# A change to a kernel

A Trainium2 kernel in raw Bass. Each change is traced through the code before it is run; then its result is given, and at the end why.

## The inputs

From the reference program:

~~~python
kernel_name = 'mk_conv_attn_hybrid_d2_conv_nchw128_r2_78ef41'
_drawn_inputs = setup_inputs
def setup_inputs(seed: int=0):
    np.random.seed(seed)
    _w = jnp.asarray
    def _rec_inputs():
        import jax
        import jax.numpy as jnp
        _gk = jax.random.key(seed)
        x = -0.0005207 + 1.001 * jax.random.normal(jax.random.fold_in(_gk, 1), (4, 64, 32, 32), jnp.float32)
        return x
    x = _rec_inputs()
    def _L0_conv_setup():
        import jax, jax.numpy as jnp
        import numpy as np
        B, C, H, W = (4, 64, 32, 32)
        MEDIA_C = 32
        key = jax.random.key(seed)
        ks = jax.random.split(key, 5)
        return {'x': jax.random.normal(ks[0], (B, C, H, W), dtype=jnp.float32), 'wq': jax.random.normal(ks[1], (MEDIA_C, C), dtype=jnp.float32) * (1.0 / np.sqrt(C)), 'wk': jax.random.normal(ks[2], (MEDIA_C, C), dtype=jnp.float32) * (1.0 / np.sqrt(C)), 'wv': jax.random.normal(ks[3], (MEDIA_C, C), dtype=jnp.float32) * (1.0 / np.sqrt(C)), 'wo': jax.random.normal(ks[4], (C, MEDIA_C), dtype=jnp.float32) * (1.0 / np.sqrt(MEDIA_C))}
    _L0_conv_all = _L0_conv_setup()
    _L0_conv_in = {k: v for k, v in _L0_conv_all.items() if k in ('wq', 'wk', 'wv', 'wo')}
    del _L0_conv_all
    def _L1_attn_setup():
        import jax, jax.numpy as jnp
        import numpy as np
        key = jax.random.key(seed)
        inputs = jax.random.normal(key, (4, 2048, 64), dtype=jnp.float32)
        return {'inputs': inputs}
    _L1_attn_all = _L1_attn_setup()
    _L1_attn_in = {k: v for k, v in _L1_attn_all.items() if k in ()}
    del _L1_attn_all
    def _L1_ffn_setup():
        import jax, jax.numpy as jnp
        import numpy as np
        B, N, D, C, E, K = (8, 4096, 64, 64, 8, 2)
        key = jax.random.key(seed)
        k0, k1, k2 = jax.random.split(key, 3)
        x = jax.random.normal(k0, (B, N, D), dtype=jnp.float32)
        router_w = jax.random.normal(k1, (D, E), dtype=jnp.float32) * 0.05
        router_b = jnp.zeros((E,), dtype=jnp.float32)
        expert_w = jax.random.normal(k2, (E, D, C), dtype=jnp.float32) * (1.0 / np.sqrt(D))
        expert_b = jnp.zeros((E, C), dtype=jnp.float32)
        return {'x': x, 'router_w': router_w, 'router_b': router_b, 'expert_w': expert_w, 'expert_b': expert_b}
    _L1_ffn_all = _L1_ffn_setup()
    _L1_ffn_in = {k: v for k, v in _L1_ffn_all.items() if k in ('router_w', 'router_b', 'expert_w', 'expert_b')}
    del _L1_ffn_all
    return {'x': x, 'L0_conv_wq': _L0_conv_in['wq'], 'L0_conv_wk': _L0_conv_in['wk'], 'L0_conv_wv': _L0_conv_in['wv'], 'L0_conv_wo': _L0_conv_in['wo'], 'L1_ffn_router_w': _L1_ffn_in['router_w'], 'L1_ffn_router_b': _L1_ffn_in['router_b'], 'L1_ffn_expert_w': _L1_ffn_in['expert_w'], 'L1_ffn_expert_b': _L1_ffn_in['expert_b']}
def setup_inputs(seed=0):
    import zlib
    import numpy as np
    out = dict(_drawn_inputs(seed))
    spreads = {'L1_ffn_router_b': (0.0, 0.1), 'L1_ffn_expert_b': (0.0, 0.274)}
    factors = {}
    for name, (base, spread) in spreads.items():
        noise = np.random.default_rng([zlib.crc32(name.encode()), seed]).standard_normal(out[name].shape)
        drawn = base * np.exp(spread * noise) if base else spread * noise
        out[name] = jnp.asarray(drawn.astype(out[name].dtype))
    for name, factor in factors.items():
        out[name] = (out[name] * factor).astype(out[name].dtype)
    return out
~~~

## The kernel

This version passes the check below. Parts that the changes do not touch are left out, as marked.

~~~python
from contextlib import ExitStack
import concourse.bass as bass
from concourse import mybir
ALU = mybir.AluOpType
ACT = mybir.ActivationFunctionType
AX = mybir.AxisListType
F32 = mybir.dt.float32
F32R = mybir.dt.float32r
F16 = mybir.dt.float16
P = 128
B, C, N, M, E = 4, 64, 1024, 32, 8
CHUNK = 512
T = N // P
EPS = 1e-5
ONE = M
ROW = 3 * M
# ... lines 17 to 22 stand in the diff
BODY = []
LAST = []
for j in range(T):
    BODY += [f"s{j}"] + [f"mx{i}" for i in MX_AT[j]] + {6: ["yT-"], 7: ["mrow"]}.get(j, [])
# ... lines 27 to 37 stand in the diff
    return ([n for n, b in uses if b == buf] or [None])[-1]
def col(tile):
    return (tile % 2) * CHUNK + (tile // 2) * P
def build(nc, x, wq, wk, wv, wo, rw, rb, ew, eb, out):
    ctx = ExitStack()
    with ctx:
        def sb(name, shape, dt=F32):
            return ctx.enter_context(nc.sbuf_tensor(name, shape, dt))
        def sem(name):
            return ctx.enter_context(nc.semaphore(name))
        ident = sb("ident", [P, P])
# ... lines 49 to 61 left out
        e1 = sb("e1", [P, E * C], F32R)
        e2 = sb("e2", [P, E * C], F32R)
# ... lines 64 to 67 left out
        eb_blk = sb("eb_blk", [T * E, T, C])
# ... lines 69 to 72 left out
        kst = sb("kst", [P, N], F32R)
# ... lines 74 to 95 left out
        tok2 = sb("tok2", [P, T, C])
        odiv = sb("odiv", [P, T, C])
        stats2 = sb("stats2", [P, T, 6])
        sm2 = sb("sm2", [P, 7, T])
        cen2 = sb("cen2", [P, T, C])
        wdup = sb("wdup", [P, T, 2, C])
        wst = sb("wst", [P, N], F32R)
# ... lines 103 to 106 left out
        cand2 = sb("cand2", [P, T, E])
        landing = sb("landing", [P, 1])
        pick1 = sb("pick1", [P, T, E])
        pick2 = sb("pick2", [P, T, E])
# ... lines 111 to 119 stand in the diff
        y = sb("y", [P, T, C])
        ob = sb("ob", [P, CHUNK])
        ring = ctx.enter_context(nc.psum_tensor("ring", [P, RING, 2, CHUNK], F32))
        acc1 = ctx.enter_context(nc.psum_tensor("acc1", [P, CHUNK], F32))
        acc2 = ctx.enter_context(nc.psum_tensor("acc2", [P, CHUNK], F32))
        s_fill = sem("ring_filled")
# ... lines 126 to 131 left out
        s_x = [sem(f"x_loaded{b}") for b in range(B)]
# ... lines 133 to 147 left out
        s_mrow = sem("maxrow_ready")
# ... lines 149 to 168 left out
        s_oT = sem("att2_read")
        s_t2 = sem("rinv2_ready")
        s_tk2 = sem("tok2_ready")
        s_ln2 = sem("ln2_step")
# ... lines 173 to 178 stand in the diff
        s_lg1 = sem("logits_first_part")
        s_lg = sem("logits_ready")
        s_top = sem("top2_step")
        s_gap = sem("logit_gap_ready")
        s_eg = sem("gap_exp_ready")
        s_gate = sem("gates_ready")
        s_gT = sem("gates_turned")
        s_gt = sem("gates_transposed")
        s_gb = sem("expert_bias_summed")
        s_gbs = sem("ybias_ready")
# ... lines 189 to 195 stand in the diff
        s_ob_free = sem("ob_free")
# ... lines 197 to 203 stand in the diff
        RELEASE.update({f"e{g}": (s_prod, T // 2, T // 2 + g + 1) for g in range(T // 2)})
        NEXT = {"q+", "k+", "vx+", "mrow", "po"} | {f"mx{i}" for i in range(T)} | {f"st{j}" for j in range(T)}
        def release(name, part, i):
            s, per, at = RELEASE[name]
            image = i + (part == "body" and name in NEXT) - (name == "yT-")
            return s, image * per + at
        def place(part, name, i):
            uses = {"first": FIRST, "body": BODY, "last": LAST}[part]
            idx = use(uses, name)
            k = uses[idx][1]
            before = last_use(uses[:idx], k)
            if part == "first":
                return k, idx, (before, "first", 0) if before else None
            if part == "body":
                before = (before, "body", i) if before else (last_use(BODY, k), "body", i - 1)
                return k, len(FIRST) + i * len(BODY) + idx, before
            before = (before, "last", B - 1) if before else (last_use(BODY, k), "body", B - 2)
            return k, len(FIRST) + (B - 1) * len(BODY) + idx, before
        class Steps:
            def __init__(self, engine, s, per_image, b):
                self.engine, self.s, self.per, self.base, self.n = engine, s, per_image, b * per_image, 0
            def then(self, instruction):
                self.n += 1
                instruction.then_inc(self.s, 1)
                self.engine.wait_ge(self.s, self.base + self.n)
            def end(self):
                assert self.n == self.per, (self.n, self.per)
        block = ctx.enter_context(nc.Block())
        @block.sync
        def _(sp):
# ... lines 234 to 243 left out
            for h in range(2):
                sp.dma_start(e_in[h * C:(h + 1) * C, :, :], ew.rearrange("e d c -> d e c")).then_inc(s_ew, 16)
                sp.dma_start(r_in[h * C:(h + 1) * C, :], rw).then_inc(s_ew, 16)
            sp.dma_start(rb_all[:, :], rb.rearrange("(a e) -> a e", a=1).to_broadcast([P, E])).then_inc(s_ew, 16)
            for t in range(T):
                sp.dma_start(eb_in[t * E:(t + 1) * E, :], eb).then_inc(s_ew, 16)
            for b in range(2, B):
                load_x(b)
            def store(b, image):
                sp.wait_ge(s_ob, b + 2)
                for h in range(2):
                    sp.dma_start(image[:, h * CHUNK:(h + 1) * CHUNK], ob[h * C:(h + 1) * C, :]).then_inc(s_out, 16)
                sp.wait_ge(s_out, 2 * 16 * (b + 1))
                sp.sem_inc(s_ob_free, 1)
            flat = out.rearrange("b c h w -> (b c) (h w)")
# ... lines 259 to 265 stand in the diff
            pool.memset(ident[:, :], 0.0).then_inc(s_pool, 1)
            pool.wait_ge(s_pool, 1)
            pool.affine_select(out=ident[:, :], in_=ident[:, :], compare_op=ALU.not_equal, fill=1.0, base=0,
# ... lines 269 to 273 left out
            pool.memset(minus_half[:, :], -0.5).then_inc(s_half, T // 2)
            pool.memset(y[:, :, :], 0.0).then_inc(s_y, 1)
            pool.memset(gate[:, T:2 * T, :], 0.0).then_inc(s_gbs, 1)
            pool.memset(xin[:, B, :], 0.0).then_inc(s_prod, T // 2)
            for e in range(E):
                last = pool.memset(ramp[:, :, e:e + 1], float(E - e))
# ... lines 280 to 286 left out
            def rstd(b, s_ve, s_rs, sm):
                pool.wait_ge(s_ve, b + 1)
                pool.tensor_tensor(sm[:, 3, :], sm[:, 2, :], minus_half[:, :], ALU.pow).then_inc(s_rs, 1)
            def split_x(b, slot):
                pool.wait_ge(s_xr, b + 1)
                first = xst[C:P, :]
                pool.tensor_tensor(first, slot, first.bitcast(F32), ALU.subtract).then_inc(s_xs, 1)
                pool.wait_ge(s_xs, b + 1)
            def split_qk(b):
                pool.wait_ge(s_qf, b)
                first = qst[M:2 * M, :]
                pool.tensor_tensor(first, qk_f[M:2 * M, :], first.bitcast(F32), ALU.subtract).then_inc(s_qks, 1)
                pool.wait_ge(s_qks, 2 * b + 1)
                pool.wait_ge(s_kf, b)
                first = kst[2 * M:3 * M, :]
                pool.tensor_tensor(first, qk_f[2 * M:3 * M, :], first.bitcast(F32), ALU.subtract).then_inc(s_qks, 1)
                pool.wait_ge(s_qks, 2 * b + 2)
# ... lines 304 to 317 stand in the diff
            pool.wait_ge(s_rs1, 1)
            split_qk(1)
            with pool.Fori(0, B - 1) as i:
                pool.wait_ge(s_y, i + 1)
                split_x(i + 2, xin[C:P, bass.ds(i + 2, 1), :].rearrange("p a n -> p (a n)"))
                rstd(i, s_ve2, s_rs2, sm2)
                rstd(i + 1, s_ve1, s_rs1, sm1)
                tree = Steps(pool, s_tree, 2 * (T // 2) + 1, i)
                sum_pair(i, 0, tree)
# ... lines 327 to 339 stand in the diff
                k, _, before = place(part, name, i)
                if before:
                    pe.wait_ge(*release(*before))
                return ring[:, k]
            def flat(buf):
                return buf.rearrange("p a n -> p (a n)")
            def project_qk(part, i, b, which, name):
# ... lines 347 to 349 left out
                for h in range(2):
                    rows = xst[:, h * CHUNK:(h + 1) * CHUNK]
                    pe.matmul(buf[0:ROW, h, :], w1[:, which].rearrange("p r m -> p (r m)"), rows, start=True, stop=False)
                    mm = pe.matmul(buf[0:ROW, h, :], w2[:, which].rearrange("p r m -> p (r m)"), rows, start=False, stop=True)
                mm.then_inc(s_fill, 1)
            def project_v(part, i, name):
                buf = take(part, name, i)
                for tile in range(T):
# ... lines 358 to 360 left out
                    mm = pe.matmul(buf[:, tile // 4, o:o + M + C], toks, vx2[:, :], start=False, stop=True)
                mm.then_inc(s_fill, 1)
            def max_scores(part, i, b, tile):
# ... lines 364 to 366 left out
                for h in range(2):
                    mm = pe.matmul(buf[:, h, :], kst[0:ROW, col(tile):col(tile) + P], qst[0:ROW, h * CHUNK:(h + 1) * CHUNK],
                                   start=True, stop=True)
                mm.then_inc(s_fill, 1)
            def max_row(part, i, b):
                buf = take(part, "mrow", i)
                pe.wait_ge(s_nm, 2 * (b + 1))
                for tile in range(T):
                    c = col(tile)
                    mm = pe.matmul(flat(buf)[0:ROW + 2, c:c + P], nmax[:, tile, :], ident_r[:, :], start=True, stop=True)
# ... lines 377 to 385 stand in the diff
            def weigh(acc, stationary, prob, j, s_p, s_sum, b):
                pe.wait_ge(s_p, T * b + j + 1)
                for h in range(2):
                    mm = pe.matmul(acc[h * C:(h + 1) * C, :], stationary[:, j, :], prob[:, j % 2, h * CHUNK:(h + 1) * CHUNK],
                                   start=(j == 0), stop=(j == T - 1))
                if j == T - 1:
                    mm.then_inc(s_sum, 1)
            def project_out(part, i, b):
                buf = take(part, "po", i)
                pe.wait_ge(s_agg, b + 1)
                for t in range(4):
                    o = (t % 2) * 2 * (C + 1)
                    mm = pe.matmul(buf[:, t // 2, o:o + 2 * (C + 1)], agg[:, t * P:(t + 1) * P],
                                   wo_blk[:, :, :].rearrange("p h c -> p (h c)"), start=True, stop=True)
                mm.then_inc(s_fill, 1)
            def u_transposed(b):
# ... lines 402 to 404 left out
                for which, bank in enumerate((acc1, acc2)):
                    for tile in range(T):
                        c = col(tile)
                        mm = pe.transpose(bank[:, :].bitcast(F16)[:, c:c + P],
                                          uhl[:, tile, which:which + 2, :].rearrange("p a c -> p (a c)"), ident_h[:, :])
                    mm.then_inc(s_uT, 1)
            def scores2(part, i, b, j):
# ... lines 412 to 415 left out
                for h in range(2):
                    pe.matmul(buf[:, h, :], z, zst[:, h * CHUNK:(h + 1) * CHUNK], start=True, stop=False)
                    mm = pe.matmul(buf[:, h, :], z, zsw[:, h * CHUNK:(h + 1) * CHUNK], start=False, stop=True)
                mm.then_inc(s_fill, 1)
            y_flat = y[:, :, :].rearrange("p t c -> p (t c)")
            def back_transposed(part, i, name, src, s_src, value):
                buf = take(part, name, i)
                pe.wait_ge(s_src, value)
                for t in range(4):
                    mm = pe.transpose(buf[:, 0, t * P:(t + 1) * P], src[:, t * P:(t + 1) * P], ident[:, :])
                mm.then_inc(s_fill, 1)
            def att2_transposed(b):
                pe.wait_ge(s_att2, b + 1)
# ... lines 429 to 444 stand in the diff
                                   start=True, stop=True)
                mm.then_inc(s_fill, 1)
            def experts(part, i, b, g):
                buf = take(part, f"e{g}", i)
                for h in range(2):
                    toks = wst[:, col(2 * g + h):col(2 * g + h) + P]
                    pe.matmul(buf[:, h, :], toks, e1[:, :], start=True, stop=False)
                    mm = pe.matmul(buf[:, h, :], toks, e2[:, :], start=False, stop=True)
                mm.then_inc(s_fill, 1)
            def gates_transposed(b):
                pe.wait_ge(s_oT, b + 1)
                pe.wait_ge(s_gate, b + 1)
                pe.transpose(acc2[:, 0:P], gate[:, :, :].rearrange("p t e -> p (t e)"), ident[:, :]).then_inc(s_gT, 1)
            def expert_bias(b):
                pe.wait_ge(s_gt, b + 1)
                pe.matmul(acc2[:, :], gate_t[:, :], eb_blk[:, :, :].rearrange("p t c -> p (t c)"),
                          start=True, stop=True).then_inc(s_gb, 1)
# ... lines 462 to 473 left out
                max_scores("first", 0, 0, tile)
# ... lines 475 to 489 left out
            with pe.Fori(0, B - 1) as i:
                for j in range(T):
                    scores2("body", i, i, j)
                    for tile in MX_AT[j]:
                        max_scores("body", i, i + 1, tile)
                    if j == 7:
                        max_row("body", i, i + 1)
                    if j:
                        weigh(acc2, u, prob2, j - 1, s_p2, s_av2, i)
                    if j == 6:
                        back_transposed("body", i, "yT-", y_flat, s_y, i + 1)
                scores1("body", i, i + 1, 0)
                weigh(acc2, u, prob2, T - 1, s_p2, s_av2, i)
                for j in range(1, T):
# ... lines 504 to 526 stand in the diff
                if j:
                    weigh(acc2, u, prob2, j - 1, s_p2, s_av2, b)
                if j == 6:
# ... lines 530 to 545 stand in the diff
                k, n, _ = place(part, name, i)
                act.wait_ge(s_fill, n + 1)
                return ring[:, k]
            def flat(buf):
                return buf.rearrange("p a n -> p (a n)")
            def round_x(slot):
                act.activation(xst[:, :], slot, ACT.Copy).then_inc(s_xr, 1)
            def round_q(part, i, name):
                act.activation(qst[0:ROW, :], flat(filled(part, name, i))[0:ROW, :], ACT.Copy).then_inc(s_qr, 1)
            def round_k(part, i, name):
                act.activation(kst[0:ROW, :], flat(filled(part, name, i))[0:ROW, :], ACT.Copy).then_inc(s_kr, 1)
            def keep_whole(part, i, name, rows, s):
                buf = filled(part, name, i)
                act.activation(qk_f[rows, :], flat(buf)[rows, :], ACT.Copy).then_inc(s, 1)
            def values(part, i, b, name):
                buf = filled(part, name, i)
                b4 = buf[:, :, 0:4 * (M + C)].rearrange("p a (t c) -> p a t c", c=M + C)
                act.activation(val[:, :, 0:M].rearrange("p (a t) c -> p a t c", a=2), b4[:, :, :, 0:M],
                               ACT.Copy).then_inc(s_vx, 1)
                act.wait_ge(s_tk1, b)
                act.activation(xt[:, :, :].rearrange("p (a t) c -> p a t c", a=2), b4[:, :, :, M:M + C],
# ... lines 567 to 574 stand in the diff
                act.activation(prob2[:, j % 2, :], flat(filled(part, f"s{j}", i)), ACT.Exp, bias=shift[:, :],
                               accum_out=rsum2[:, j:j + 1]).then_inc(s_p2, 1)
            def copy_sums(dst, src, s_sum, b, s_ready):
                act.wait_ge(s_sum, b + 1)
                act.activation(dst, src, ACT.Copy).then_inc(s_ready, 1)
            def copy_high(b):
                act.wait_ge(s_un, b + 1)
                act.activation(uhl[:, :, 2, :], u[:, :, :], ACT.Copy).then_inc(s_uh, 1)
# ... lines 583 to 590 stand in the diff
            def copy_gates(b):
                act.wait_ge(s_gT, b + 1)
                act.activation(gate_t[:, :], acc2[0:T * E, 0:P], ACT.Copy).then_inc(s_gt, 1)
            def result(part, name, i, image):
                buf = filled(part, name, i)
                act.wait_ge(s_ob_free, image + 1)
                act.activation(ob[:, :], buf[:, 0, :], ACT.Copy).then_inc(s_ob, 1)
# ... lines 598 to 600 left out
            for r in range(3):
                act.activation(w1[:, :, r, :], buf[:, 0, 0:2 * M].rearrange("p (a m) -> p a m", a=2), ACT.Copy).then_inc(s_wr1, 1)
# ... lines 603 to 619 left out
            values("first", 0, 1, "vx+")
            copy_high(0)
            stack_swapped(0)
            for b in range(2, B):
                act.wait_ge(s_x[b], 32)
            with act.Fori(0, B - 1) as i:
                for j in range(T - 1):
# ... lines 627 to 643 stand in the diff
                copy_gates(i)
                keep_whole("body", i, "k+", slice(2 * M, 3 * M), s_kf)
                values("body", i, i + 2, "vx+")
                copy_sums(ybias[:, :, :].rearrange("p t c -> p (t c)"), acc2[:, :], s_gb, i, s_gbs)
                copy_high(i + 1)
                stack_swapped(i + 1)
            b = B - 1
            for j in range(T):
                exp2("last", b, j)
# ... lines 653 to 663 stand in the diff
                k, n, _ = place(part, name, i)
                dve.wait_ge(s_fill, n + 1)
                return ring[:, k]
            def flat(buf):
                return buf.rearrange("p a n -> p (a n)")
            def wide(a, n):
                return a.unsqueeze(2).to_broadcast([P, T, n])
            def split_x(b, slot):
                dve.wait_ge(s_xr, b + 1)
                lo = xst[C:P, :]
                dve.tensor_tensor(lo, slot, lo.bitcast(F32), ALU.subtract).then_inc(s_xs, 1)
            def split_q(part, i, b):
                buf = filled(part, "q", i)
                dve.wait_ge(s_qr, b + 1)
                lo = qst[M:2 * M, :]
                dve.tensor_tensor(lo, flat(buf)[M:2 * M, :], lo.bitcast(F32), ALU.subtract).then_inc(s_qks, 1)
            def split_k(part, i, b):
                buf = filled(part, "k", i)
                dve.wait_ge(s_kr, b + 1)
                lo = kst[2 * M:3 * M, :]
                dve.tensor_tensor(lo, flat(buf)[2 * M:3 * M, :], lo.bitcast(F32), ALU.subtract).then_inc(s_qks, 1)
            def row_max(part, i, tile):
                dve.tensor_reduce(rowmax[:, tile:tile + 1], flat(filled(part, f"mx{tile}", i)), AX.X, ALU.max).then_inc(s_mx, 1)
            def negate_max(b):
                dve.wait_ge(s_mx, T * (b + 1))
                hi = nmax[:, :, ROW:ROW + 1]
                rm = rowmax[:, :].unsqueeze(2)
                dve.tensor_scalar(hi, rm, -1.0, None, ALU.mult).then_inc(s_nm, 1)
# ... lines 692 to 697 stand in the diff
                r4 = rinv1[:, :].rearrange("p (a t) -> p a t", a=2).unsqueeze(3)
                dve.reciprocal(r4, po[:, :, :, C:C + 1]).then_inc(s_t1, 1)
                dve.wait_ge(s_t1, b + 1)
                dve.tensor_tensor(tdiv[:, :, :].rearrange("p (a t) c -> p a t c", a=2), po[:, :, :, 0:C],
                                  r4.to_broadcast([P, 2, 4, C]), ALU.mult).then_inc(s_po, 1)
                dve.wait_ge(s_po, b + 1)
                dve.wait_ge(s_vx, 2 * b + 2)
                dve.tensor_tensor(tok1[:, :, :], tdiv[:, :, :], xt[:, :, :], ALU.add).then_inc(s_tk1, 1)
            def norm_stats(tok, s_tok, stats, sm, cen, s_ln, s_ve, s_cen, b):
                dve.wait_ge(s_tok, b + 1)
                ln = Steps(dve, s_ln, 3, b)
                for tile in range(T):
                    last = dve.bn_stats(stats[:, tile, :], tok[:, tile, :])
# ... lines 711 to 722 left out
            def normalize1(b):
                dve.wait_ge(s_cen1, b + 1)
                dve.wait_ge(s_rs1, b + 1)
                dve.tensor_tensor(u[:, :, :], cen1[:, :, :], wide(sm1[:, 3, :], C), ALU.mult).then_inc(s_un, 1)
                dve.wait_ge(s_un, b + 1)
                dve.tensor_copy(uhl[:, :, 0, :], u[:, :, :]).then_inc(s_uh1, 1)
                dve.wait_ge(s_uh1, b + 1)
                dve.tensor_tensor(uhl[:, :, 1, :], u[:, :, :], uhl[:, :, 0, :], ALU.subtract).then_inc(s_u, 1)
            def stack_u(b):
                dve.wait_ge(s_uT, 2 * b + 1)
                dve.tensor_copy(zst[:, :], acc1[:, :].bitcast(F16)).then_inc(s_z, 1)
            def tokens2(b):
                dve.wait_ge(s_p2, T * (b + 1))
                dve.reciprocal(rinv2[:, :], rsum2[:, :]).then_inc(s_t2, 1)
                dve.wait_ge(s_t2, b + 1)
                dve.wait_ge(s_o, b + 1)
                dve.tensor_tensor(odiv[:, :, :], acc2[:, :].rearrange("p (t c) -> p t c", c=C), wide(rinv2[:, :], C),
# ... lines 740 to 755 stand in the diff
                dve.tensor_tensor(lg_1[:, :, :], parts[:, :, 0, :],
                                  rb_all[:, :].unsqueeze(1).to_broadcast([P, T, E]), ALU.add).then_inc(s_lg1, 1)
                dve.wait_ge(s_lg1, b + 1)
                dve.tensor_tensor(lg[:, :, :], parts[:, :, 1, :], lg_1[:, :, :], ALU.add).then_inc(s_lg, 1)
                dve.wait_ge(s_lg, b + 1)
                top = Steps(dve, s_top, 9, b)
                dve.tensor_copy(landing[:, :], lg[:, 0, 0:1])
                for tile in range(T):
                    last = dve.max(top8[:, tile, :], lg[:, tile, :])
                top.then(last)
                dve.tensor_tensor(gm[:, 2, :], top8[:, :, 1], top8[:, :, 0], ALU.subtract).then_inc(s_gap, 1)
# ... lines 767 to 781 left out
                dve.tensor_tensor(pick2[:, :, :], pick2[:, :, :], wide(gm[:, 6, :], E), ALU.mult)
                top.then(dve.tensor_tensor(pick1[:, :, :], pick1[:, :, :], wide(gm[:, 5, :], E), ALU.mult))
                top.end()
                dve.tensor_tensor(gate[:, 0:T, :], pick1[:, :, :], pick2[:, :, :], ALU.add).then_inc(s_gate, 1)
            def weigh_experts(part, i, b, g):
                buf = filled(part, f"e{g}", i)
# ... lines 788 to 796 stand in the diff
            dve.memset(qst[ROW:ROW + 2, :].bitcast(F32), 1.0)
            dve.memset(shift[:, :], -SHIFT).then_inc(s_shift, 1)
            split_x(0, xin[C:P, 0, :])
            buf = filled("first", "w3", 0)
            dve.wait_ge(s_wr1, 4)
            dve.tensor_tensor(w2[:, :, :, :], buf[:, 0, 0:2 * M].rearrange("p (a m) -> p a m", a=2).unsqueeze(2)
                              .to_broadcast([P, 2, 3, M]), w1[:, :, :, :].bitcast(F32), ALU.subtract).then_inc(s_wts, 1)
            dve.memset(vx2[:, M:M + C].bitcast(F32), 0.0)
            dve.tensor_tensor(vx2[:, 0:M], buf[:, 0, 2 * M:3 * M], vx1[:, 0:M].bitcast(F32), ALU.subtract).then_inc(s_wts, 1)
# ... lines 806 to 810 left out
            dve.tensor_copy(ident_h[:, :], ident[:, :])
            split_q("first", 0, 0)
            split_k("first", 0, 0)
# ... lines 814 to 819 stand in the diff
            dve.tensor_tensor(r12[:, 1, :], r_in[:, :], r12[:, 0, :].bitcast(F32), ALU.subtract).then_inc(s_es, 1)
            dve.wait_ge(s_const, 5)
            dve.tensor_tensor(eb_blk[:, :, :], eb_in[:, :].unsqueeze(1).to_broadcast([T * E, T, C]),
                              tile_mask[:, :].unsqueeze(2).to_broadcast([T * E, T, C]), ALU.mult).then_inc(s_es, 1)
            tokens1("first", 0, 0)
            norm_stats(tok1, s_tk1, stats1, sm1, cen1, s_ln1, s_ve1, s_cen1, 0)
            normalize1(0)
            stack_u(0)
            with dve.Fori(0, B - 1) as i:
# ... lines 829 to 865 stand in the diff
    import numpy as _np
    import concourse.bacc as _bacc
    from concourse import mybir as _mybir
# ... lines 869 to 875 left out
    shape = inputs["x"].shape
# ... lines 877 to 879 left out
~~~

## The check

Each version is built for the chip and then run in the instruction-level simulator with its race detector on. The run must end, and the outputs must be finite and agree with the reference within bounds. A version can fail by a data race, a semaphore race, a deadlock, NaN or inf, wrong values, a read of memory that it has not written, or a refusal by the build. The simulator fills memory that was never written with NaN and refuses most reads of bytes that still belong to an earlier tile.

## Change 1, to the kernel above

~~~diff
--- before.py
+++ after.py
@@ -17,6 +17,10 @@
 ROOT_C = float(C) ** 0.5
 SHIFT = float(C) / 2
 RING = 3
+WHOLE = [(0, T)]
+HALVES = [(0, T // 2), (T // 2, T)]
+ON_POOL = [0, 2]
+SUM_ORDER = [1, 0, 3, 2]
 MX_AT = [[], [0, 1], [2, 3], [4], [5], [6], [7], []]
 FIRST = (["w3", "wo", "q", "k", "vx"] + [f"mx{i}" for i in range(T)] + ["mrow"] + [f"st{j}" for j in range(T)]
          + ["q+", "k+", "po", "vx+"])
@@ -27,11 +31,14 @@
     LAST += [f"s{j}"] + ["yT-"] * (j == 6)
 for j in range(T):
     BODY += [f"st{j}"] + {5: ["wT"], 7: ["rt"]}.get(j, [])
-BODY = [(name, (n + 2) % RING) for n, name in enumerate(BODY)]
-BODY += [("q+", 0), ("k+", 1), ("po", 2), ("e0", 0), ("vx+", 2), ("e1", 1), ("e2", 0), ("e3", 1)]
-LAST += ["wT", "rt", "e0", "e1", "e2", "e3", "yT"]
-LAST = [(name, (n + 2) % RING) for n, name in enumerate(LAST)]
+BODY = [(name, n % RING) for n, name in enumerate(BODY)]
+BODY += [("q+", 1), ("k+", 2), ("po", 0), ("e0", 1), ("e1", 0), ("vx+", 2), ("e3", 2), ("e2", 1)]
+LAST += ["wT2", "rt", "e0", "e1", "e2", "e3"]
+LAST = [(name, n % RING) for n, name in enumerate(LAST)]
 FIRST = [(name, n % RING) for n, name in enumerate(FIRST)]
+def chunks(a, piece):
+    lo, hi = piece
+    return a.rearrange("p (h n) -> p h n", h=2)[:, :, lo // 2 * P:hi // 2 * P]
 def use(uses, name):
     return [n for n, _ in uses].index(name)
 def last_use(uses, buf):
@@ -111,9 +118,9 @@
         gm = sb("gm", [P, 7, T])
         gate = sb("gate", [P, 2 * T, E])
         gate_t = sb("gate_t", [T * E, P])
-        prod = sb("prod", [P, T // 2, 2, E, C])
-        half = sb("half", [P, 2, E // 2, C])
-        quart = sb("quart", [P, 2, E // 4, C])
+        prod = sb("prod", [P, T // 2, E, 2, C])
+        half = sb("half", [P, E // 2, 2, C])
+        quart = sb("quart", [P, E // 4, 2, C])
         ysum = sb("ysum", [P, T, C])
         ybias = sb("ybias", [P, T, C])
         yres = sb("yres", [P, T, C])
@@ -173,6 +180,7 @@
         s_ve2 = sem("var2_ready")
         s_cen2 = sem("centered2_ready")
         s_rs2 = sem("rstd2_ready")
+        s_wT = sem("w_transposed")
         s_w = sem("w_ready")
         s_wr = sem("w_rounded")
         s_ws = sem("w_split")
@@ -189,7 +197,8 @@
         s_prod = sem("prods_ready")
         s_half = sem("prods_used")
         s_tree = sem("tree_step")
-        s_tail = sem("tail_step")
+        s_tail = sem("last_experts_summed")
+        s_yT = sem("last_y_turned")
         s_y = sem("y_ready")
         s_ob = sem("out_ready")
         s_out = sem("out_stored")
@@ -197,7 +206,7 @@
         RELEASE = {"w3": (s_wts, 3, 3), "wo": (s_wblk, 2, 2), "q": (s_qks, 2, 1), "k": (s_qks, 2, 2), "vx": (s_vx, 2, 2),
                    "q+": (s_qf, 1, 1), "k+": (s_kf, 1, 1), "vx+": (s_vx, 2, 4),
                    "mrow": (s_mrow, 2, 2), "po": (s_po, 1, 1),
-                   "wT": (s_ws, 1, 1), "rt": (s_lg, 1, 1), "yT": (s_ob, 1, 2), "yT-": (s_ob, 1, 2)}
+                   "wT": (s_ws, 1, 1), "wT2": (s_ws, 1, 2), "rt": (s_lg, 1, 1), "yT-": (s_ob, 1, 2)}
         RELEASE.update({f"mx{i}": (s_mx, T, i + 1) for i in range(T)})
         RELEASE.update({f"st{j}": (s_p1, T, j + 1) for j in range(T)})
         RELEASE.update({f"s{j}": (s_p2, T, j + 1) for j in range(T)})
@@ -259,7 +268,12 @@
             sp.sem_inc(s_ob_free, 2)
             with sp.Fori(0, B - 1) as i:
                 store(i, flat[bass.ds(i * C, C), :])
-            store(B - 1, flat[(B - 1) * C:B * C, :])
+            for half_sum in range(2):
+                sp.wait_ge(s_ob, B + 1 + half_sum)
+                lo, hi = half_sum * CHUNK // 2, (half_sum + 1) * CHUNK // 2
+                for h in range(2):
+                    sp.dma_start(flat[(B - 1) * C:B * C, h * CHUNK + lo:h * CHUNK + hi], ob[h * C:(h + 1) * C, lo:hi]).then_inc(s_out, 16)
+            sp.wait_ge(s_out, 2 * 16 * (B + 1))
         @block.gpsimd
         def _(pool):
             pool.memset(wo4[:, :, :], 0.0).then_inc(s_const, 1)
@@ -304,14 +318,14 @@
             def sum_pair(b, g, tree):
                 pool.wait_ge(s_prod, (T // 2) * (b + 1) + g + 1)
                 p = prod[:, g]
-                pool.tensor_tensor(half[:, :, :, :], p[:, :, 0:4, :], p[:, :, 4:8, :], ALU.add).then_inc(s_half, 1)
+                pool.tensor_tensor(half[:, :, :, :], p[:, 0:E // 2], p[:, E // 2:E], ALU.add).then_inc(s_half, 1)
                 pool.wait_ge(s_half, (T // 2) * (b + 1) + g + 1)
-                tree.then(pool.tensor_tensor(quart[:, :, :, :], half[:, :, 0:2, :], half[:, :, 2:4, :], ALU.add))
-                tree.then(pool.tensor_tensor(ysum[:, 2 * g:2 * g + 2, :], quart[:, :, 0, :], quart[:, :, 1, :], ALU.add))
-            def residual(b, tiles, tree):
-                tree.then(pool.tensor_tensor(yres[:, 0:tiles, :], ysum[:, 0:tiles, :], tok2[:, 0:tiles, :], ALU.add))
+                tree.then(pool.tensor_tensor(quart[:, :, :, :], half[:, 0:E // 4], half[:, E // 4:E // 2], ALU.add))
+                tree.then(pool.tensor_tensor(ysum[:, 2 * g:2 * g + 2, :], quart[:, 0], quart[:, 1], ALU.add))
+            def residual(b, tree):
+                tree.then(pool.tensor_tensor(yres[:, :, :], ysum[:, :, :], tok2[:, :, :], ALU.add))
                 pool.wait_ge(s_gbs, b + 2)
-                pool.tensor_tensor(y[:, 0:tiles, :], yres[:, 0:tiles, :], ybias[:, 0:tiles, :], ALU.add).then_inc(s_y, 1)
+                pool.tensor_tensor(y[:, :, :], yres[:, :, :], ybias[:, :, :], ALU.add).then_inc(s_y, 1)
             pool.wait_ge(s_const, 5)
             split_x(1, xin[C:P, 1, :])
             rstd(0, s_ve1, s_rs1, sm1)
@@ -327,13 +341,18 @@
                 split_qk(i + 2)
                 for g in range(1, T // 2):
                     sum_pair(i, g, tree)
-                residual(i, T, tree)
+                residual(i, tree)
                 tree.end()
-            rstd(B - 1, s_ve2, s_rs2, sm2)
-            tree = Steps(pool, s_tree, 2 * (T // 2) + 1, B - 1)
-            for g in range(T // 4):
-                sum_pair(B - 1, g, tree)
-            residual(B - 1, T // 2, tree)
+            b = B - 1
+            rstd(b, s_ve2, s_rs2, sm2)
+            for n, g in enumerate(ON_POOL):
+                pool.wait_ge(s_prod, (T // 2) * (b + 1) + g + 1)
+                pool.tensor_tensor(half[:, :, :, :], prod[:, g, 0:E // 2], prod[:, g, E // 2:E], ALU.add).then_inc(s_half, 1)
+                pool.wait_ge(s_half, (T // 2) * (b + 1) + n + 1)
+                pool.tensor_tensor(quart[:, :, :, :], half[:, 0:E // 4], half[:, E // 4:E // 2], ALU.add).then_inc(s_tree, 1)
+                pool.wait_ge(s_tree, b * (2 * (T // 2) + 1) + n + 1)
+                pool.tensor_tensor(ysum[:, 2 * g:2 * g + 2, :], quart[:, 0], quart[:, 1], ALU.add).then_inc(s_tail, 1)
+                pool.wait_ge(s_tail, n + 1)
         @block.tensor
         def _(pe):
             def take(part, name, i):
@@ -377,9 +396,9 @@
                 mm.then_inc(s_fill, 1)
             def scores1(part, i, b, j):
                 buf = take(part, f"st{j}", i)
+                if j == 0:
+                    pe.wait_ge(s_mrow, 2 * (b + 1))
                 for h in range(2):
-                    if j == 0:
-                        pe.wait_ge(s_mrow, 2 * b + h + 1)
                     mm = pe.matmul(buf[:, h, :], qst[0:ROW + 2, col(j):col(j) + P], kst[0:ROW + 2, h * CHUNK:(h + 1) * CHUNK],
                                    start=True, stop=True)
                 mm.then_inc(s_fill, 1)
@@ -429,16 +448,18 @@
                 for t in range(4):
                     mm = pe.transpose(acc2[:, t * P:(t + 1) * P], att2[:, t * P:(t + 1) * P], ident[:, :])
                 mm.then_inc(s_o, 1)
-            def w_transposed(part, i, b):
-                buf = take(part, "wT", i)
-                pe.wait_ge(s_w, b + 1)
-                for tile in range(T):
-                    c = col(tile)
-                    mm = pe.transpose(flat(buf)[:, c:c + P], wdup[:, tile].rearrange("p a c -> p (a c)"), ident[:, :])
-                mm.then_inc(s_fill, 1)
+            def w_transposed(part, i, b, pieces):
+                buf = take(part, "wT" if part == "body" else "wT2", i)
+                for n, (lo, hi) in enumerate(pieces):
+                    pe.wait_ge(s_w, b + n + 1)
+                    for tile in range(lo, hi):
+                        c = col(tile)
+                        mm = pe.transpose(flat(buf)[:, c:c + P], wdup[:, tile].rearrange("p a c -> p (a c)"), ident[:, :])
+                    mm.then_inc(s_wT, 1)
+                pe.sem_inc(s_fill, 1)
             def route(part, i, b):
                 buf = take(part, "rt", i)
-                pe.wait_ge(s_ws, b + 1)
+                pe.wait_ge(s_ws, b + (1 if part == "body" else len(HALVES)))
                 for tile in range(T):
                     toks = wst[:, col(tile):col(tile) + P]
                     mm = pe.matmul(buf[:, 0, tile * 2 * E:(tile + 1) * 2 * E], toks, r12[:, :, :].rearrange("p a e -> p (a e)"),
@@ -504,23 +525,23 @@
                     scores1("body", i, i + 1, j)
                     if j == 1:
                         att2_transposed(i)
+                    if j == 7:
+                        route("body", i, i)
                     weigh(acc1, val, prob1, j - 1, s_p1, s_av1, i + 1)
                     if j == 5:
-                        w_transposed("body", i, i)
-                    if j == 7:
-                        route("body", i, i)
+                        w_transposed("body", i, i, WHOLE)
                 project_qk("body", i, i + 2, 0, "q+")
                 weigh(acc1, val, prob1, T - 1, s_p1, s_av1, i + 1)
                 project_qk("body", i, i + 2, 1, "k+")
                 project_out("body", i, i + 1)
                 gates_transposed(i)
                 experts("body", i, i, 0)
+                experts("body", i, i, 1)
                 expert_bias(i)
                 project_v("body", i, "vx+")
-                experts("body", i, i, 1)
-                experts("body", i, i, 2)
                 experts("body", i, i, 3)
                 u_transposed(i + 1)
+                experts("body", i, i, 2)
             b = B - 1
             for j in range(T):
                 scores2("last", b, b, j)
@@ -530,16 +551,30 @@
                     back_transposed("last", b, "yT-", y_flat, s_y, b + 1)
             weigh(acc2, u, prob2, T - 1, s_p2, s_av2, b)
             att2_transposed(b)
-            w_transposed("last", b, b)
+            w_transposed("last", b, b, HALVES)
             route("last", b, b)
             experts("last", b, b, 0)
             experts("last", b, b, 1)
+            experts("last", b, b, 2)
             gates_transposed(b)
-            expert_bias(b)
-            experts("last", b, b, 2)
             experts("last", b, b, 3)
-            pe.wait_ge(s_tail, 2 * (T // 4) + 2)
-            back_transposed("last", b, "yT", y_flat, s_y, b + 2)
+            pe.wait_ge(s_tk2, B)
+            pe.wait_ge(s_gt, B)
+            for t in SUM_ORDER:
+                part_sum = acc1[:, t * P:(t + 1) * P]
+                pe.matmul(part_sum, tok2[:, 2 * t:2 * t + 2, :].rearrange("p h c -> p (h c)"), ident[:, :], start=True, stop=False)
+                pe.matmul(part_sum, eb_blk[:, 2 * t:2 * t + 2, :].rearrange("p h c -> p (h c)"), gate_t[:, :],
+                          start=False, stop=False)
+                if t in ON_POOL:
+                    pe.wait_ge(s_tail, ON_POOL.index(t) + 1)
+                    mm = pe.matmul(part_sum, ysum[:, 2 * t:2 * t + 2, :].rearrange("p h c -> p (h c)"), ident[:, :],
+                                   start=False, stop=True)
+                else:
+                    pe.wait_ge(s_prod, (T // 2) * B + t + 1)
+                    for e in range(E):
+                        mm = pe.matmul(part_sum, prod[:, t, e].rearrange("p h c -> p (h c)"), ident[:, :],
+                                       start=False, stop=(e == E - 1))
+                mm.then_inc(s_yT, 1)
         @block.scalar
         def _(act):
             def filled(part, name, i):
@@ -567,8 +602,7 @@
                                ACT.Copy).then_inc(s_vx, 1)
             def max_row(part, i):
                 buf = filled(part, "mrow", i)
-                for h in range(2):
-                    act.activation(kst[ROW:ROW + 2, h * CHUNK:(h + 1) * CHUNK], buf[ROW:ROW + 2, h, :], ACT.Copy).then_inc(s_mrow, 1)
+                act.activation(kst[ROW:ROW + 2, 0:CHUNK], buf[ROW:ROW + 2, 0, :], ACT.Copy).then_inc(s_mrow, 1)
             def exp1(part, i, j):
                 act.activation(prob1[:, j % 2, :], flat(filled(part, f"st{j}", i)), ACT.Exp).then_inc(s_p1, 1)
             def exp2(part, i, j):
@@ -583,8 +617,11 @@
             def stack_swapped(b):
                 act.wait_ge(s_uT, 2 * b + 2)
                 act.activation(zsw[:, :], acc2[:, :].bitcast(F16), ACT.Copy).then_inc(s_z, 1)
-            def round_w(part, i):
-                act.activation(wst[:, :], flat(filled(part, "wT", i)), ACT.Copy).then_inc(s_wr, 1)
+            def round_w(part, i, b, pieces):
+                k, _, _ = place(part, "wT" if part == "body" else "wT2", i)
+                for n, piece in enumerate(pieces):
+                    act.wait_ge(s_wT, b + n + 1)
+                    act.activation(chunks(wst[:, :], piece), chunks(flat(ring[:, k]), piece), ACT.Copy).then_inc(s_wr, 1)
             def gap_exp(b):
                 act.wait_ge(s_gap, b + 1)
                 act.activation(gm[:, 3, :], gm[:, 2, :], ACT.Exp).then_inc(s_eg, 1)
@@ -627,17 +664,17 @@
                     exp2("body", i, j)
                     if j == 4:
                         round_x(xin[:, bass.ds(i + 2, 1), :].rearrange("p a n -> p (a n)"))
+                result("body", "yT-", i, i)
+                exp2("body", i, T - 1)
                 max_row("body", i)
-                exp2("body", i, T - 1)
-                result("body", "yT-", i, i)
                 exp1("body", i, 0)
                 copy_sums(att2[:, :], acc2[:, :], s_av2, i, s_att2)
                 for j in range(1, T):
                     exp1("body", i, j)
                     if j == 5:
-                        round_w("body", i)
+                        round_w("body", i, i, WHOLE)
+                round_q("body", i, "q+")
                 gap_exp(i)
-                round_q("body", i, "q+")
                 copy_sums(agg[:, :], acc1[:, :], s_av1, i + 1, s_agg)
                 keep_whole("body", i, "q+", slice(M, 2 * M), s_qf)
                 round_k("body", i, "k+")
@@ -653,11 +690,14 @@
                 if j == 7:
                     result("last", "yT-", b, b)
             copy_sums(att2[:, :], acc2[:, :], s_av2, b, s_att2)
-            round_w("last", b)
+            round_w("last", b, b, HALVES)
             gap_exp(b)
             copy_gates(b)
-            copy_sums(ybias[:, :, :].rearrange("p t c -> p (t c)"), acc2[:, :], s_gb, b, s_gbs)
-            result("last", "yT", b, b + 1)
+            act.wait_ge(s_ob_free, B + 1)
+            for half_sum in range(2):
+                act.wait_ge(s_yT, 2 * (half_sum + 1))
+                cols = slice(half_sum * CHUNK // 2, (half_sum + 1) * CHUNK // 2)
+                act.activation(ob[:, cols], acc1[:, cols], ACT.Copy).then_inc(s_ob, 1)
         @block.vector
         def _(dve):
             def filled(part, name, i):
@@ -692,6 +732,9 @@
                 dve.wait_ge(s_nm, 2 * b + 1)
                 dve.scalar_tensor_tensor(out=nmax[:, :, ROW + 1:ROW + 2], in0=rm, scalar=-1.0, in1=hi.bitcast(F32),
                                          op0=ALU.mult, op1=ALU.subtract).then_inc(s_nm, 1)
+            def max_row(part, i):
+                buf = filled(part, "mrow", i)
+                dve.tensor_copy(kst[ROW:ROW + 2, CHUNK:N], buf[ROW:ROW + 2, 1, :]).then_inc(s_mrow, 1)
             def tokens1(part, i, b):
                 buf = filled(part, "po", i)
                 po = buf[:, :, 0:4 * (C + 1)].rearrange("p a (t c) -> p a t c", c=C + 1)
@@ -740,16 +783,19 @@
                                   ALU.mult).then_inc(s_oT, 1)
                 dve.wait_ge(s_oT, b + 1)
                 dve.tensor_tensor(tok2[:, :, :], odiv[:, :, :], tok1[:, :, :], ALU.add).then_inc(s_tk2, 1)
-            def normalize2(b):
+            def normalize2(b, pieces):
                 dve.wait_ge(s_cen2, b + 1)
                 dve.wait_ge(s_rs2, b + 1)
-                dve.tensor_tensor(wdup[:, :, :, :], cen2[:, :, :].unsqueeze(2).to_broadcast([P, T, 2, C]),
-                                  sm2[:, 3, :].unsqueeze(2).unsqueeze(3).to_broadcast([P, T, 2, C]), ALU.mult).then_inc(s_w, 1)
-            def split_w(part, i, b):
-                buf = filled(part, "wT", i)
-                dve.wait_ge(s_wr, b + 1)
-                lo = wst[C:P, :]
-                dve.tensor_tensor(lo, flat(buf)[C:P, :], lo.bitcast(F32), ALU.subtract).then_inc(s_ws, 1)
+                for lo, hi in pieces:
+                    shape = [P, hi - lo, 2, C]
+                    dve.tensor_tensor(wdup[:, lo:hi, :, :], cen2[:, lo:hi, :].unsqueeze(2).to_broadcast(shape),
+                                      sm2[:, 3, lo:hi].unsqueeze(2).unsqueeze(3).to_broadcast(shape), ALU.mult).then_inc(s_w, 1)
+            def split_w(part, i, b, pieces):
+                k, _, _ = place(part, "wT" if part == "body" else "wT2", i)
+                for n, piece in enumerate(pieces):
+                    dve.wait_ge(s_wr, b + n + 1)
+                    lo = chunks(wst[C:P, :], piece)
+                    dve.tensor_tensor(lo, chunks(flat(ring[:, k])[C:P, :], piece), lo.bitcast(F32), ALU.subtract).then_inc(s_ws, 1)
             def top2(part, i, b):
                 buf = filled(part, "rt", i)
                 parts = buf[:, 0, 0:2 * T * E].rearrange("p (t a e) -> p t a e", a=2, e=E)
@@ -788,9 +834,9 @@
                 if g == 0:
                     dve.wait_ge(s_gate, b + 1)
                 dve.wait_ge(s_half, (T // 2) * b + g + 1)
-                gates = gate[:, 2 * g:2 * g + 2, :].rearrange("p t e -> p (t e)").unsqueeze(2).to_broadcast([P, 2 * E, C])
-                dve.tensor_tensor(prod[:, g].rearrange("p t e c -> p (t e) c"),
-                                  flat(buf).rearrange("p (x c) -> p x c", c=C), gates, ALU.mult).then_inc(s_prod, 1)
+                gates = gate[:, 2 * g:2 * g + 2, :].unsqueeze(3).to_broadcast([P, 2, E, C])
+                dve.tensor_tensor(prod[:, g].rearrange("p e h c -> p h e c"), buf.rearrange("p h (e c) -> p h e c", c=C),
+                                  gates, ALU.mult).then_inc(s_prod, 1)
             dve.wait_ge(s_const, 2)
             dve.tensor_copy(ident_r[:, :], ident[:, :])
             dve.tensor_tensor(vx1[:, M:M + C], ident[:, 0:C], ident[:, C:P], ALU.add).then_inc(s_wts, 1)
@@ -814,6 +860,7 @@
             for tile in range(T):
                 row_max("first", 0, tile)
             negate_max(0)
+            max_row("first", 0)
             dve.wait_ge(s_er, 2)
             dve.tensor_tensor(e2[:, :], e_in[:, :, :].rearrange("p e c -> p (e c)"), e1[:, :].bitcast(F32),
                               ALU.subtract).then_inc(s_es, 1)
@@ -829,37 +876,28 @@
                 for tile in range(T):
                     row_max("body", i, tile)
                 negate_max(i + 1)
+                max_row("body", i)
                 tokens2(i)
                 norm_stats(tok2, s_tk2, stats2, sm2, cen2, s_ln2, s_ve2, s_cen2, i)
-                normalize2(i)
-                split_w("body", i, i)
+                normalize2(i, WHOLE)
+                split_w("body", i, i, WHOLE)
                 top2("body", i, i)
                 tokens1("body", i, i + 1)
                 norm_stats(tok1, s_tk1, stats1, sm1, cen1, s_ln1, s_ve1, s_cen1, i + 1)
                 weigh_experts("body", i, i, 0)
+                normalize1(i + 1)
                 weigh_experts("body", i, i, 1)
-                normalize1(i + 1)
+                stack_u(i + 1)
                 weigh_experts("body", i, i, 2)
-                stack_u(i + 1)
                 weigh_experts("body", i, i, 3)
             b = B - 1
             tokens2(b)
             norm_stats(tok2, s_tk2, stats2, sm2, cen2, s_ln2, s_ve2, s_cen2, b)
-            normalize2(b)
-            split_w("last", b, b)
+            normalize2(b, HALVES)
+            split_w("last", b, b, HALVES)
             top2("last", b, b)
             for g in range(T // 2):
                 weigh_experts("last", b, b, g)
-            tail = Steps(dve, s_tail, 2 * (T // 4) + 2, 0)
-            for g in range(T // 4, T // 2):
-                dve.wait_ge(s_prod, (T // 2) * (b + 1) + g + 1)
-                for h in range(2):
-                    tail.then(dve.tensor_reduce(ysum[:, 2 * g + h, :], prod[:, g, h].rearrange("p e c -> p c e"), AX.X, ALU.add))
-            rest = slice(T // 2, T)
-            tail.then(dve.tensor_tensor(yres[:, rest, :], ysum[:, rest, :], tok2[:, rest, :], ALU.add))
-            dve.wait_ge(s_gbs, b + 2)
-            tail.then(dve.tensor_tensor(y[:, rest, :], yres[:, rest, :], ybias[:, rest, :], ALU.add))
-            tail.end()
 _INS = ["x", "L0_conv_wq", "L0_conv_wk", "L0_conv_wv", "L0_conv_wo", "L1_ffn_router_w", "L1_ffn_router_b",
         "L1_ffn_expert_w", "L1_ffn_expert_b"]
 def kernel(**inputs):
~~~

### Trace

1. Hunks in order.
 - Constants, `BODY`/`LAST` slots, and a `chunks` view.
 - `prod`, `half` and `quart` become [e, h, c].
 - New semaphores `s_wT` and `s_yT`; `s_tail` is reused.
 - `RELEASE` gains `wT2` and loses `yT`.
 - SP: the final store is split into two column halves.
 - Pool: `sum_pair` and `residual` reshaped, new tail over `ON_POOL`.
 - PE: the `scores1` wait, `w_transposed` in pieces with `pe.sem_inc(s_fill, 1)`, `route` and expert order, and a final sum in `acc1`.
 - ACT: half of `max_row`, `round_w` pieces, `result` and `gap_exp` order, final copy from `acc1`.
 - DVE: the other half of `max_row`, pieces in `normalize2`/`split_w`, `prod` layout, order of `normalize1`/`stack_u`, old tail removed.

2. Body slots. Indices run 0 s0, 1 s1, 2 mx0, ..., 15 yT-, 16 s7, 17 mrow, 18 to 23 st0 to st5, 24 wT, 25 st6, 26 st7, 27 rt, then q+ 1, k+ 2, po 0, e0 1, e1 0, vx+ 2, e3 2, e2 1. PE issues q+, k+, po, e0, e1, vx+, e3, e2 in that order, so fill counts match `place`. wT (slot 0) waits for st3, rt (0) for wT, po (0) for rt, e1 (0) for po, vx+ (2) for k+, e3 (2) for vx+, and e2 (1) for e0.

3. First trip. s0, s1 and mx0 take slots 0, 1 and 2. Their previous body uses are e1, e2 and e3 with i-1 = -1, giving `s_prod` targets 2, 3 and 4, which `then_inc(s_prod, T // 2)` already meets. Are FIRST's po (0), vx+ (1) and k+ (2) drained? s0 needs zst and zsw for image 0. They come after `tokens1("first", 0, 0)` on DVE and, on ACT, after `values("first", 0, 1, "vx+")`, `copy_high(0)`, `stack_swapped(0)`. The exact wait in `scores2` is left out, but the final operands depend on these. ACT is strict FIFO by the Trainium skill's TensorE page. No fault shown.

4. Deadlock in the body tail? DVE runs weigh 0, normalize1, weigh 1, stack_u, weigh 2, weigh 3. stack_u waits for u_transposed, which PE issues after e3. e3 waits for vx+ to be read, and ACT reads it after `s_tk1` >= i+2, which `tokens1` has already set. u_transposed precedes e2, and weigh 2 waits for e2. No cycle. `route` before weigh(6) needs `s_ws`, set after ACT's exp1(5) and round_w, neither of which needs weigh(6).

5. LAST slots. s6 0, yT- 1, s7 2, wT2 0, rt 1, e0 2, e1 0, e2 1, e3 2. e1 waits `s_ws` >= 3+2 = 5; three body increments plus two halves give 5. e3 waits `s_prod` >= 12+5 = 17, reached by weigh 0. The counts close.

6. mrow. ACT reads `buf[.., 0, :]` and DVE reads `buf[.., 1, :]`: separate 2 KiB banks. The DVE output starts at partition 96. Each adds one, and PE waits for 2(b+1), so both are required. `kst` columns 0:512 and 512:1024 are covered.

7. Final numbers. `matmul(part_sum, tok2[:, 2t:2t+2], ident)` gives rows (h c), columns of pair t, which matches `col`. eb_blk (64 rows) by gate_t (64 rows) adds the expert bias. prod[:, t, e] is contiguous [h, c]. Each group starts only after the one before has stopped, so a later `start=True` clears bits of a finished group, not its data. The values agree with the old tail.

8. Output counts. Results 0 to 3 bring `s_ob` to 4; the two final copies bring 5 and 6, which SP awaits. `s_ob_free` reaches 2+3 = 5 = B+1 after store 2. `s_out` is 96+64 = 160 = 32*5. Closed.

9. Pool tail. `s_half` targets are 17 and 18 after 16; `s_tree` targets 28 and 29 after 27; `s_tail` 1 and 2. half and quart are reused only after these waits. ysum for pairs 0 and 2 is written before PE reads it behind `s_tail`.

10. `pe.sem_inc(s_fill, 1)`. In the body, st5's matmuls, weigh(4) and eight transposes precede it. weigh(4) waits for exp1(4), which covers st4 but not st5; `take` covers st3. The Trainium skill's PSUM page says a sequencer instruction's increment may fire while a matmul is in flight. So ACT's wait for st5 could be met by wT's increment. In the last image weigh(7) has already waited for s7, so nothing is pending there. Whether this `sem_inc` is handled by the sequencer alone or behind the matmuls is not shown in the code. The suspicion stays possible, not certain.

11. `w_transposed("last", b, b, HALVES)`. Tiles 0..3 have columns 0, 512, 128, 640: columns 0:256 of both banks of slot 0. Tiles 4..7 have 256, 768, 384, 896: columns 256:512 of the same two banks. After tile 3, `s_wT` becomes 4, and ACT's `act.wait_ge(s_wT, b + n + 1)` with n = 0 lets it read `chunks(flat(ring[:, k]), piece)` over all partitions. PE waits only for `s_w` >= 5, from DVE, and then writes tiles 4..7. Does anything make PE wait for ACT's first read? `s_wr` is awaited by DVE only, and `s_w` comes from `normalize2`, whose second piece awaits no ACT read. Nothing orders the pair. The byte ranges are disjoint, but bank and quadrant are the same.

12. The same slot again. DVE's `split_w` piece 0 waits `s_wr` >= 4 and then reads columns 0:256. ACT, once `s_wT` >= 5, reads columns 256:512 of the same banks, partitions 64 to 127 shared. No wait orders ACT's second read against DVE's first. The Trainium skill's PSUM page states that ScalarE and VectorE reads collide too, at disjoint columns of one bank.

13. The final sum. t = 1 and t = 0 fill acc1 columns 0:256 and raise `s_yT` to 2. ACT then runs `act.activation(ob[:, cols], acc1[:, cols], ...)` for columns 0:256, while PE goes on to t = 3 and writes columns 384:512 of acc1, the same single bank. PE's next waits are `s_prod` (pair 3) and `s_tail`, none from ACT. Once again a PE write and an ACT read share a bank unordered.

14. Other legality. The `prod` output view has three free dims with strides 64, 128, 1, and the gates are read with a zero step on c; `normalize2` already used the three-free-dim form. No dtype change reaches PSUM writes from ACT or DVE. Nothing else is found.

15. Weighing. Slots, counts, values and waits for data close. Steps 11 to 13 leave three same-bank accesses by different engines with no ordering on any schedule; step 10 is earlier in the run but depends on how the increment is carried out. The forecast is a PSUM bank conflict between unordered accesses, first in the last image's wT2 slot. The remaining doubt is whether disjoint columns are let through.

Verdict before the run: it fails with a data race (chance of passing: 38 in 100).

### Result

The version failed with a semaphore race.

~~~text
SemaphoreRace: PE (I-669) increments semaphore 100:ring_filled from 50 to 51 and is not ordered after Activation (I-1080)'s wait for it >= 50, which can be met by PE (I-655) (incremented it to 50) and also by this update: on hardware the wait may pass after either.
~~~

## Trying a fix

Step 10 found it: `pe.sem_inc(s_fill, 1)` is PE I-669, raising `ring_filled` to 51. I-655 is st5's increment, 26+23+1 = 50, awaited by Activation I-1080. The added increment needs order behind matmul completion, so the final transpose must carry it; `s_wT` then serves only earlier pieces.

~~~diff
--- before.py
+++ after.py
@@ -456,6 +456,5 @@
                         c = col(tile)
                         mm = pe.transpose(flat(buf)[:, c:c + P], wdup[:, tile].rearrange("p a c -> p (a c)"), ident[:, :])
-                    mm.then_inc(s_wT, 1)
-                pe.sem_inc(s_fill, 1)
+                    mm.then_inc(s_fill if n == len(pieces) - 1 else s_wT, 1)
             def route(part, i, b):
                 buf = take(part, "rt", i)
@@ -619,7 +618,10 @@
                 act.activation(zsw[:, :], acc2[:, :].bitcast(F16), ACT.Copy).then_inc(s_z, 1)
             def round_w(part, i, b, pieces):
-                k, _, _ = place(part, "wT" if part == "body" else "wT2", i)
+                k, at, _ = place(part, "wT" if part == "body" else "wT2", i)
                 for n, piece in enumerate(pieces):
-                    act.wait_ge(s_wT, b + n + 1)
+                    if n == len(pieces) - 1:
+                        act.wait_ge(s_fill, at + 1)
+                    else:
+                        act.wait_ge(s_wT, n + 1)
                     act.activation(chunks(wst[:, :], piece), chunks(flat(ring[:, k]), piece), ACT.Copy).then_inc(s_wr, 1)
             def gap_exp(b):
~~~

Each wT use still adds one to `s_fill`, now on a matrix instruction behind st5's in PE order. The body's only piece waits for that count; the last image's first half waits for `s_wT` >= 1, its second for `s_fill`. DVE still follows `s_wr`. The main risk is the bank sharing of steps 11 to 13, which this patch leaves and the early stop may have hidden; a check by bytes would let it through. Chance of passing: 68 in 100.

The patched version failed with a data race.

~~~text
PsumBankConflict: PSUM bank conflict (core 0): Activation READ(ring) and the earlier PE WRITE(ring) both use PSUM bank 0, partitions 0-31, and nothing orders them: the earlier instruction is PE instruction #759 and engine Activation is only synchronized with PE instructions through #756. Two engines may not access one 2048-byte PSUM bank within the same 32-partition quadrant at the same time, reads included and whether or not their bytes overlap (here partitions 0-127 on PE and 0-127 on Activation): the bank is one single-ported RAM per partition and the hardware does not arbitrate. On trn2 the NEFF runs to completion and NRT reports TRAINIUM_NC_ERROR_TYPE_PSUM_COLLISION (NRT_EXEC_COMPLETED_WITH_ERR, code 1004), a colliding read can return corrupted data and a colliding Activation or DVE write is mostly dropped; measured for every pairing of a PE write, an Activation read or write and a DVE read or write in one block, clean across quadrants and across banks. Order the two with a semaphore wait, or put them on different banks. (neuron-cc's scheduler fences such pairs, in a pass concou
~~~

### A second try, on top of the first

The semaphore race is gone; its repair held, and a second fault that it hid now shows. In the last image `HALVES` cuts tiles at 4. Since `col` sends even tiles to one bank and odd tiles to the other, both pieces touch both banks. PE #759, tile 6's transpose, writes bank 0 while Activation, synchronized through #756, reads piece 0. Steps 11 and 12 name this pair and the matching DVE read; step 13 names the same slip in `acc1`. The message is cut after its advice. Each piece needs its own bank: even tiles, then odd tiles, keep the overlap where waits would remove it. The last pair of sums can use `acc2`, free once `s_gt` reaches B.

~~~diff
--- before.py
+++ after.py
@@ -18,6 +18,6 @@
 SHIFT = float(C) / 2
 RING = 3
-WHOLE = [(0, T)]
-HALVES = [(0, T // 2), (T // 2, T)]
+WHOLE = [(0, 1)]
+HALVES = [(0, 2), (1, 2)]
 ON_POOL = [0, 2]
 SUM_ORDER = [1, 0, 3, 2]
@@ -38,6 +38,6 @@
 FIRST = [(name, n % RING) for n, name in enumerate(FIRST)]
 def chunks(a, piece):
-    lo, hi = piece
-    return a.rearrange("p (h n) -> p h n", h=2)[:, :, lo // 2 * P:hi // 2 * P]
+    first, step = piece
+    return a[:, first * (N // step):(first + 1) * (N // step)]
 def use(uses, name):
     return [n for n, _ in uses].index(name)
@@ -451,9 +451,9 @@
             def w_transposed(part, i, b, pieces):
                 buf = take(part, "wT" if part == "body" else "wT2", i)
-                for n, (lo, hi) in enumerate(pieces):
+                for n, (first, step) in enumerate(pieces):
                     pe.wait_ge(s_w, b + n + 1)
-                    for tile in range(lo, hi):
-                        c = col(tile)
-                        mm = pe.transpose(flat(buf)[:, c:c + P], wdup[:, tile].rearrange("p a c -> p (a c)"), ident[:, :])
+                    for m in range(T // step):
+                        c = col(first + step * m)
+                        mm = pe.transpose(flat(buf)[:, c:c + P], wdup[:, first * (T // step) + m].rearrange("p a c -> p (a c)"), ident[:, :])
                     mm.then_inc(s_fill if n == len(pieces) - 1 else s_wT, 1)
             def route(part, i, b):
@@ -561,5 +561,5 @@
             pe.wait_ge(s_gt, B)
             for t in SUM_ORDER:
-                part_sum = acc1[:, t * P:(t + 1) * P]
+                part_sum = (acc1 if t < 2 else acc2)[:, t * P:(t + 1) * P]
                 pe.matmul(part_sum, tok2[:, 2 * t:2 * t + 2, :].rearrange("p h c -> p (h c)"), ident[:, :], start=True, stop=False)
                 pe.matmul(part_sum, eb_blk[:, 2 * t:2 * t + 2, :].rearrange("p h c -> p (h c)"), gate_t[:, :],
@@ -700,5 +700,5 @@
                 act.wait_ge(s_yT, 2 * (half_sum + 1))
                 cols = slice(half_sum * CHUNK // 2, (half_sum + 1) * CHUNK // 2)
-                act.activation(ob[:, cols], acc1[:, cols], ACT.Copy).then_inc(s_ob, 1)
+                act.activation(ob[:, cols], (acc1, acc2)[half_sum][:, cols], ACT.Copy).then_inc(s_ob, 1)
         @block.vector
         def _(dve):
@@ -789,8 +789,11 @@
                 dve.wait_ge(s_cen2, b + 1)
                 dve.wait_ge(s_rs2, b + 1)
-                for lo, hi in pieces:
-                    shape = [P, hi - lo, 2, C]
-                    dve.tensor_tensor(wdup[:, lo:hi, :, :], cen2[:, lo:hi, :].unsqueeze(2).to_broadcast(shape),
-                                      sm2[:, 3, lo:hi].unsqueeze(2).unsqueeze(3).to_broadcast(shape), ALU.mult).then_inc(s_w, 1)
+                for first, step in pieces:
+                    count = T // step
+                    shape = [P, count, 2, C]
+                    cen = cen2[:, :, :].rearrange("p (q s) c -> p s q c", s=step)[:, first, :, :]
+                    scale = sm2[:, 3, :].rearrange("p (q s) -> p s q", s=step)[:, first, :]
+                    dve.tensor_tensor(wdup[:, first * count:(first + 1) * count, :, :], cen.unsqueeze(2).to_broadcast(shape),
+                                      scale.unsqueeze(2).unsqueeze(3).to_broadcast(shape), ALU.mult).then_inc(s_w, 1)
             def split_w(part, i, b, pieces):
                 k, _, _ = place(part, "wT" if part == "body" else "wT2", i)
~~~

PE fills one bank while Activation reads the other, and DVE reads a bank only after Activation has left it. `wdup` holds each piece as one contiguous block, and every wait count stays as it was. The sums of pairs 3 and 2 go to `acc2`, whose gate read ends before `s_gt` reaches B. What remains at risk is the stepped view of `cen2` and `sm2`, or a bank pair hidden in left-out lines. Chance of passing: 85 in 100.

The patched version passed the check.

The run confirms both repairs together; the patched version was not run on a chip. Both faults are cured: the two-piece overlap stays, with even and odd tiles in place of the first and last four. No run tested the `acc2` hunk alone. In the first try "the final transpose must carry it" is too strong: `pe.wait_ge` on the last transpose's `s_wT` before the `sem_inc` also gives the order.

## Why change 1 failed

The first rule comes from the Trainium skill's PSUM page: semaphore operations run on the sequencer, which waits only for dispatch of earlier engine work. So the bare increment can land while st5's matmul is in flight and let ACT read an unfinished bank, on a chip too by that page (not run). Before the change the last transpose carried the increment, and by the TensorE page matmuls complete in program order.

The second rule is from the same PSUM page: two engines may not access one bank and quadrant at once, even at disjoint columns. Before the change ACT waited for all eight transposes, DVE for ACT's single copy, and the last result was read only after all its transposes.

The trace in hindsight. Step 10 found the exact pair, then set it aside as "possible, not certain" because it was "not shown" whether the increment runs on the sequencer. The page it cited lists semaphore operations as sequencer instructions, so that question was already answered.

Step 15 then placed the `wT2` bank conflict first, although its own text put step 10 earlier in the run: the body's first trip precedes the last image. Its claim that the "waits for data close" is false as well: ACT's wait for st5's fill does not, since the bare increment can meet it. A semaphore wait that two unordered increments can meet needs no unlucky timing to be reported.

The doubt in step 15, whether disjoint columns are let through, was settled by the second run: the checker refuses a PE write beside an ACT read in one bank of `ring`, the kind of pair in step 11. The pairs of steps 12 and 13 were never reported by themselves; the patched version removes them by giving each half its own bank.

To carry over. When a counted completion increment moves from an engine instruction to a standalone `sem_inc`, check whether an earlier instruction's increment to the same semaphore, or the work that the moved increment stood for, can still be pending. If no wait or explicit drain covers it, another engine's wait for that count can be met too early. When work on PSUM is cut into pieces so that engines overlap, cut it along banks or 32-partition quadrants, not merely along columns, or order the accesses with semaphore waits.
